# A change to a kernel

A Trainium2 kernel in raw Bass. Each change is traced through the code before it is run; then its result is given, and at the end why.

## The inputs

From the reference program:

~~~python
kernel_name = 'mk_seq_postln_d1_jaxref_r8_dfd1be'
_drawn_inputs = setup_inputs
def setup_inputs(seed: int=0):
    np.random.seed(seed)
    _w = jnp.asarray
    def _L0_attn_setup():
        import jax, jax.numpy as jnp
        import numpy as np
        EPS = 1e-06
        def _rmsnorm(x, w):
            ms = jnp.mean(jnp.square(x), axis=-1, keepdims=True)
            return x * jax.lax.rsqrt(ms + EPS) * w
        key = jax.random.key(seed)
        k1, k2, k3 = jax.random.split(key, 3)
        B, T, D = (4, 512, 128)
        d_inner = D
        x = jax.random.normal(k1, (B, T, D), dtype=jnp.float32)
        w_norm = jnp.ones((D,), dtype=jnp.float32)
        W_in = jax.random.normal(k2, (D, 3 * d_inner), dtype=jnp.float32) / np.sqrt(D)
        lambda_log = jnp.full((d_inner,), -0.5, dtype=jnp.float32)
        W_out = jax.random.normal(k3, (d_inner, D), dtype=jnp.float32) / np.sqrt(d_inner)
        return {'x': x, 'w_norm': w_norm, 'W_in': W_in, 'lambda_log': lambda_log, 'W_out': W_out}
    _L0_attn_in = _L0_attn_setup()
    def _L0_ffn_setup():
        import jax, jax.numpy as jnp
        import numpy as np
        HIDDEN = 128
        INTER = 256
        NUM_EXPERTS = 8
        TOPK = 2
        STD = 0.02
        key = jax.random.key(seed)
        k1, k2, k3, k4 = jax.random.split(key, 4)
        return {'hidden_states': jax.random.normal(k1, (1, 256, HIDDEN), dtype=jnp.float32), 'w1': jax.random.normal(k2, (NUM_EXPERTS, 2 * INTER, HIDDEN), dtype=jnp.float32) * STD, 'w2': jax.random.normal(k3, (NUM_EXPERTS, HIDDEN, INTER), dtype=jnp.float32) * STD, 'router_w': jax.random.normal(k4, (NUM_EXPERTS, HIDDEN), dtype=jnp.float32) * STD}
    _L0_ffn_in = _L0_ffn_setup()
    _d = {'L0_attn_x': _L0_attn_in['x'], 'L0_attn_w_norm': _L0_attn_in['w_norm'], 'L0_attn_W_in': _L0_attn_in['W_in'], 'L0_attn_lambda_log': _L0_attn_in['lambda_log'], 'L0_attn_W_out': _L0_attn_in['W_out'], 'L0_ffn_w1': _L0_ffn_in['w1'], 'L0_ffn_w2': _L0_ffn_in['w2'], 'L0_ffn_router_w': _L0_ffn_in['router_w']}
    _x0 = _d['L0_attn_x']
    _d['L0_attn_x'] = jax.random.normal(jax.random.fold_in(jax.random.key(seed), 1), (8, 1024, 128), dtype=_x0.dtype)
    del _x0
    return _d
def setup_inputs(seed=0):
    import zlib
    import numpy as np
    out = dict(_drawn_inputs(seed))
    spreads = {'L0_attn_w_norm': (1.0, 0.6), 'L0_attn_lambda_log': (-0.5, 0.6)}
    factors = {'L0_ffn_w1': 8.0, 'L0_ffn_w2': 8.0, 'L0_ffn_router_w': 8.0}
    for name, (base, spread) in spreads.items():
        noise = np.random.default_rng([zlib.crc32(name.encode()), seed]).standard_normal(out[name].shape)
        drawn = base * np.exp(spread * noise) if base else spread * noise
        out[name] = jnp.asarray(drawn.astype(out[name].dtype))
    for name, factor in factors.items():
        out[name] = (out[name] * factor).astype(out[name].dtype)
    return out
~~~

## The kernel

This version passes the check below. Parts that the changes do not touch are left out, as marked.

~~~python
import concourse.bass as bass
from concourse import mybir
from contextlib import ExitStack
F32 = mybir.dt.float32
BF16 = mybir.dt.bfloat16
I32 = mybir.dt.int32
ALU = mybir.AluOpType
ACT = mybir.ActivationFunctionType
AX = mybir.AxisListType
P = 128
D = 128
E = 8
INTER = 256
SEQ = 1024
GROUP = 512
TPG = GROUP // P
SEQ_GROUPS = SEQ // GROUP
CHUNK_SEQS = (1, 2, 2, 2, 1)
CHUNKS = len(CHUNK_SEQS)
GROUPS = [SEQ_GROUPS * q for q in CHUNK_SEQS]
TILES = [TPG * g for g in GROUPS]
BLOCKS = [2 * t + E - 1 for t in TILES]
FIRST_GROUP = [sum(GROUPS[:c]) for c in range(CHUNKS + 1)]
FIRST_BLOCK = [sum(BLOCKS[:c]) for c in range(CHUNKS + 1)]
ALL_BLOCKS = FIRST_BLOCK[CHUNKS]
GELU_GROUPS = [SEQ_GROUPS, SEQ_GROUPS] + [max(GROUPS)] * (CHUNKS - 2)
MAX_GROUPS, MAX_TILES, MAX_BLOCKS = max(GROUPS), max(TILES), max(BLOCKS)
ROWS_RING = 4
GATHER_RING = 8
W_STRIDE = 2 * INTER + 2 * D
W_TURNS = 12
RESULTS_AFTER = GATHER_RING + 4
HOTS = 4
HOT_RING = 8
RMS_EPS = 1e-6
LN_EPS = 1e-5
LOWEST = -3.0e38
RSQRT_MAGIC = float(0x5F3759DF)
def mixer_parts(c):
    groups, parts = GROUPS[c], []
    hot_ticks = 2 * TILES[c] // HOTS
    hots = -4 - hot_ticks
    parts += [(-3, "token_lists", 0), (-4, "block_experts", 0), (-5, "exps", 0)]
    parts += [(hots + q, "hots", q) for q in range(hot_ticks)]
    parts += [(hots + 1 + q, "hot_sums", q) for q in range(hot_ticks)]
    parts += [(hots - 4, "rank", 0), (hots - 2, "slots", 0), (hots - 1, "slots", 1)]
    parts += [(hots - 7, "pick", 0), (hots - 6, "pick", 1)]
    logits = hots - 7 - groups
    for g in range(groups):
        parts += [(logits - 3 + g, "x1", g), (logits - 1 + g, "turn_x1", g), (logits + g, "logits", g)]
    parts += [(logits - 5, "x1_stats", 0), (logits - 4, "x1_stats", 1)]
    recur = logits - 7 - 3 * groups
    for g in range(groups):
        at = recur + 3 * g
        parts += [(at, "recur", g), (at + 1, "scan", g), (at + 3, "mix", g), (at + 4, "residual", g)]
        batch = g - g % GELU_GROUPS[c]
        if g == batch:
            parts += [(at - 2, "gelu", g)]
        first = recur + 3 * batch - 2 + 3 * (g - min(batch + GELU_GROUPS[c], groups))
        parts += [(first - 3, "normalise", g), (first - 1, "turn_x", g)]
        parts += [(first + k, "project", (g, k)) for k in range(3)]
    rms = recur - 7 - 3 * min(groups, GELU_GROUPS[c])
    parts += [(rms, "rms", 0), (rms + 1, "rms", 1)]
    parts += [(rms - groups + g, "squares", g) for g in range(groups)]
    return parts
def combine_parts(c):
    parts = [(9, "weights", 0)]
    for g in range(GROUPS[c]):
        at = 14 + 7 * g if c < CHUNKS - 2 else 16 + 9 * g
        parts += [(at, "first", g), (at + 1, "second", g), (at + 2, "out_bn", g), (at + 6, "out", g)]
    parts = [p for p in parts if p[1] != "out"]
    parts += [(at + 3, "out_stats", 0), (at + 4, "out_stats", 1)]
    parts += [(at + 5 + g, "out", g) for g in range(GROUPS[c])]
    return parts
def schedule():
    ticks = {}
    for c in reversed(range(CHUNKS)):
        for t, name, arg in mixer_parts(c):
            ticks.setdefault(FIRST_BLOCK[c] + t, []).append((name, c, arg))
    free = 0
    for c in range(CHUNKS):
# ... lines 82 to 85 left out
        free = base + parts[-1][0] + 1
    first = min(ticks)
    for q in range(W_TURNS):
        ticks[-W_TURNS - 16 + q].append(("turn_weights", 0, q))
    return first, max(ticks) + 1, ticks
FIRST_TICK, END_TICK, SCHEDULE = schedule()
BANK_T_USES = [part for t in range(FIRST_TICK, END_TICK) for part in SCHEDULE.get(t, ())
               if part[0] in ("turn_x", "turn_x1", "mix")]
TURNS = [part for part in BANK_T_USES if part[0] != "mix"]
def run_parts(tick, work):
    for name, c, arg in SCHEDULE.get(tick, ()):
        if name in work:
            work[name](c, arg)
def run_blocks(tick, lags):
    for lag, work in lags:
        n = tick - lag
        if 0 <= n < ALL_BLOCKS:
            c = max(c for c in range(CHUNKS) if FIRST_BLOCK[c] <= n)
            work(c, n - FIRST_BLOCK[c], n)
def moe_layer(nc, x, w_norm, w_in, lambda_log, w_out, w1, w2, router_w, out):
    x_rows = x.rearrange("b t d -> (b t) d")
    out_rows = out.rearrange("b t d -> (b t) d")
    def group_view(rows, g):
        r0 = g * GROUP
        return rows[r0:r0 + GROUP, :].rearrange("(p j) d -> p (j d)", j=TPG)
    x1_dram = [nc.dram_tensor(f"x1_rows_{c}", [GROUP * GROUPS[c], D], F32, kind="Internal").ap() for c in range(CHUNKS)]
    slot_dram = [nc.dram_tensor(f"slot_rows_{c}", [BLOCKS[c] * P, D], F32, kind="Internal").ap()
                 for c in range(CHUNKS)]
    with ExitStack() as ctx:
        def sb(name, shape, dt=F32):
            return ctx.enter_context(nc.sbuf_tensor(name, shape, dt))
        def bank(name):
            return ctx.enter_context(nc.psum_tensor(name, [P, 512], F32))
        def sem(name):
            return ctx.enter_context(nc.semaphore(name))
# ... lines 121 to 130 left out
        before = sb("before", [P, P], BF16)
# ... lines 132 to 189 left out
        token_of = [sb(f"token_of_{k}", [P, MAX_BLOCKS], I32) for k in range(2)]
        xg = [sb(f"xg_{k}", [P, D]) for k in range(GATHER_RING)]
        xg_t = sb("xg_t", [P, 2, P])
        w_up = sb("w_up", [P, 2, 2 * INTER])
        silu = sb("silu", [P, 2, INTER])
        y = sb("y", [P, 2, INTER])
        rows_out = sb("rows_out", [P, ROWS_RING, D])
        og = sb("og", [P, 2, MAX_TILES, D])
        s = sb("s", [P, MAX_TILES, D])
# ... lines 199 to 208 left out
        ps_x = bank("ps_x")
# ... lines 210 to 242 left out
        w_turned = sem("w_turned")
        w_t_ready = sem("w_t_ready")
        xg_ready = [sem(f"xg_ready_{k}") for k in range(GATHER_RING)]
        xg_turned = sem("xg_turned")
        xg_t_ready = sem("xg_t_ready")
        w_up_ready = sem("w_up_ready")
        h_ready = sem("h_ready")
        silu_ready = sem("silu_ready")
        y_ready = sem("y_ready")
        u_ready = sem("u_ready")
        rows_ready = sem("rows_ready")
        rank_read = sem("rank_read")
        rows_stored = [sem(f"rows_stored_{k}") for k in range(ROWS_RING)]
        og_ready = [sem(f"og_ready_{g}") for g in range(MAX_GROUPS)]
        s_done = sem("s_done")
        out_stats = sem("out_stats")
        fin_ready = sem("fin_ready")
        out_stored = [sem(f"out_stored_{c}") for c in range(CHUNKS)]
        dve_step = sem("dve_step")
        def fills(ring, k, blocks):
            return (blocks - k + ring - 1) // ring
        def og_fills(c, g):
            return 16 * 2 * TPG * sum(g < GROUPS[h] for h in range(c))
        def project_bank(c, k):
            return (ps_p, ps_h[0], ps_h[1])[k] if c == 0 else ps_p
        def w_bank(q):
            return (ps_x, ps_u)[q % 2]
        block = ctx.enter_context(nc.Block())
        @block.sync
        def _(sp):
            def load_x(c):
                if c >= 2:
                    sp.wait_ge(z_ready, FIRST_GROUP[c - 1])
                for g in range(GROUPS[c]):
                    sp.dma_start(x_in[:, c % 2, g * TPG:(g + 1) * TPG, :].rearrange("p j d -> p (j d)"),
                                 group_view(x_rows, FIRST_GROUP[c] + g)).then_inc(x_loaded[c], 16)
            def next_x(c, g):
                if g == GROUPS[c] - 1 and c + 2 < CHUNKS:
                    load_x(c + 2)
            def store_x1(c, g):
                sp.wait_ge(x1_ready, FIRST_GROUP[c] + g + 1)
                sp.dma_start(group_view(x1_dram[c], g),
                             x1[c % 3][:, g * TPG:(g + 1) * TPG, :].rearrange("p j d -> p (j d)")
                             ).then_inc(x1_stored[c], 16)
            def store_block(c, b, n):
                sp.wait_ge(rows_ready, n + 1)
                sp.dma_start(slot_dram[c][b * P:(b + 1) * P, :], rows_out[:, n % ROWS_RING, :]
                             ).then_inc(rows_stored[n % ROWS_RING], 16)
            def store_out(c, g):
                sp.wait_ge(fin_ready, FIRST_GROUP[c] + g + 1)
                sp.dma_start(group_view(out_rows, FIRST_GROUP[c] + g),
                             fin[:, g * TPG:(g + 1) * TPG, :].rearrange("p j d -> p (j d)")
                             ).then_inc(out_stored[c], 16)
            load_x(0)
            with nc.allow_non_contiguous_dma(reason="the router's 1024 weights, once"):
                sp.dma_start(router_t[:], router_w.rearrange("e d -> d e")).then_inc(w_ready, 16)
            sp.dma_start(w_in_raw[:], w_in).then_inc(w_ready, 16)
            sp.dma_start(w_norm_sb[:], w_norm.rearrange("(d o) -> d o", o=1)).then_inc(w_ready, 16)
            sp.dma_start(lam_log[:], lambda_log.rearrange("(d o) -> d o", o=1)).then_inc(w_ready, 16)
            sp.dma_start(w_out_raw[:], w_out).then_inc(w_ready, 16)
            load_x(1)
            sp.dma_start(w1_raw, w1.rearrange("e (k p) d -> p (e k) d", p=P)).then_inc(experts_in, 16)
            sp.dma_start(w2_raw[:].rearrange("p (e k) i -> p e (k i)", k=2), w2.rearrange("e p i -> p e i")
                         ).then_inc(experts_in, 16)
            for t in range(FIRST_TICK, END_TICK):
                run_blocks(t, ((2, store_block),))
                run_parts(t, {"residual": next_x, "x1": store_x1, "out": store_out})
            for c in range(CHUNKS):
                sp.wait_ge(out_stored[c], 16 * GROUPS[c])
        @block.gpsimd
        def _(gp):
            nc.gpsimd.memset(ident[:], 0.0).then_inc(consts_step, 1)
            nc.gpsimd.memset(before[:], 1.0).then_inc(consts_step, 1)
            gp.wait_ge(consts_step, 2)
            nc.gpsimd.affine_select(out=ident[:], in_=ident[:], compare_op=ALU.not_equal, fill=1.0, base=0,
                                    pattern=[[-1, P]], channel_multiplier=1).then_inc(consts_ready, 1)
            nc.gpsimd.affine_select(out=before[:], in_=before[:], compare_op=ALU.is_gt, fill=0.0, base=0,
                                    pattern=[[1, P]], channel_multiplier=-1).then_inc(consts_ready, 1)
            nc.gpsimd.memset(ones[:], 1.0).then_inc(consts_ready, 1)
            nc.gpsimd.memset(one_row[:], 1.0).then_inc(consts_ready, 1)
            for rows in picked.values():
                nc.gpsimd.memset(rows[:], 0.0).then_inc(consts_ready, 1)
            small = dict(allow_small_or_imprecise_dtypes=True)
            nc.gpsimd.iota(lane_iota[:], pattern=[[1, P]], base=0, channel_multiplier=0, **small).then_inc(consts_ready, 1)
            nc.gpsimd.iota(block_iota[:], pattern=[[1, MAX_BLOCKS]], base=0, channel_multiplier=0,
                           **small).then_inc(consts_ready, 1)
            nc.gpsimd.iota(token_f[:].rearrange("p (g j) -> p g j", j=TPG),
                           pattern=[[GROUP, MAX_GROUPS], [1, TPG]], base=0, channel_multiplier=TPG,
                           **small).then_inc(consts_ready, 1)
            nc.gpsimd.iota(first_key[:], pattern=[[0, MAX_TILES], [-1, E]], base=E, channel_multiplier=0,
                           **small).then_inc(consts_ready, 1)
            nc.gpsimd.iota(block_no[:], pattern=[[1, MAX_BLOCKS], [0, E]], base=0, channel_multiplier=0,
                           **small).then_inc(consts_ready, 1)
            def gather_block(c, b, n):
                if b == 0:
                    gp.wait_ge(x1_stored[c], 16 * GROUPS[c])
                    gp.wait_ge(tokens_known, c + 1)
                if n >= GATHER_RING:
                    gp.wait_ge(xg_turned, n - GATHER_RING + 1)
                gp.indirect_dma_start(xg[n % GATHER_RING][:], None, x1_dram[c],
                                      bass.IndirectOffsetOnAxis(ap=token_of[c % 2][:, b:b + 1], axis=0)
                                      ).then_inc(xg_ready[n % GATHER_RING], 16)
            def gather_result(c, m):
                k, i = m % 2, m // 2
                if m == 0:
                    for place in range(ROWS_RING):
                        gp.wait_ge(rows_stored[place], 16 * fills(ROWS_RING, place, FIRST_BLOCK[c + 1]))
                if c >= 1 and m % (2 * TPG) == 0:
                    gp.wait_ge(s_done, FIRST_GROUP[c - 1] + min(m // (2 * TPG) + 1, GROUPS[c - 1]))
                gp.indirect_dma_start(og[:, k, i, :], None, slot_dram[c],
                                      bass.IndirectOffsetOnAxis(ap=slot_i[c % 3][:, k, i:i + 1], axis=0)
                                      ).then_inc(og_ready[i // TPG], 16)
            results = [(c, m) for c in range(CHUNKS) for m in range(2 * TILES[c])]
            for c in range(CHUNKS):
                for b in range(BLOCKS[c]):
                    gather_block(c, b, FIRST_BLOCK[c] + b)
                    if c >= 1 and b >= RESULTS_AFTER:
                        due = b - RESULTS_AFTER + 1
                        if c < CHUNKS - 1:
                            due = max(due, -(-2 * TILES[c - 1] * due // (BLOCKS[c] - RESULTS_AFTER)))
                        while results[0][0] == c - 1 and results[0][1] < due:
                            gather_result(*results.pop(0))
            for c, m in results:
                gather_result(c, m)
        PE, ACT_ENGINE = mybir.EngineType.PE, mybir.EngineType.Activation
        CONSTS = 9 + len(picked)
        @block.tensor
        def _(pe):
            pe.wait_ge(consts_ready, CONSTS)
            pe.wait_ge(w_ready, 16 * 5)
            def free_bank_t(part):
                at = BANK_T_USES.index(part)
                if at and BANK_T_USES[at - 1][0] == "mix":
                    pe.wait_ge(z_ready, sum(use[0] == "mix" for use in BANK_T_USES[:at]))
                elif at:
                    pe.wait_ge(turn_copied, sum(use[0] != "mix" for use in BANK_T_USES[:at]))
            def turn_x(c, g):
                n = FIRST_GROUP[c] + g
                pe.wait_ge(xn_ready, n + 1)
                free_bank_t(("turn_x", c, g))
                t = ps_t[:].rearrange("p (q j) -> p j q", j=TPG)
                for j in range(TPG):
                    last = nc.tensor.transpose(t[:, j, :], x_norm[:, n % 2, j * D:(j + 1) * D], ident[:])
                last.then_inc(turned, 1)
            def project(c, g_k):
                g, k = g_k
                n = FIRST_GROUP[c] + g
                m = 3 * n + k
                if k == 0:
                    pe.wait_ge(turn_copied, TURNS.index(("turn_x", c, g)) + 1)
                if c >= 1:
                    pe.wait_ge(gates_ready, m)
                elif m >= 3:
                    pe.wait_ge(gates_ready, m - 2)
                nc.tensor.matmul(project_bank(c, k)[:], w_in_sb[:, k * D:(k + 1) * D], x_norm_t[:, n % 2, :],
                                 start=True, stop=True).then_inc(proj_ready, 1)
            def mix(c, g):
                n = FIRST_GROUP[c] + g
                pe.wait_ge(state_ready, n + 1)
                free_bank_t(("mix", c, g))
                st = state[:, n % 2, :].rearrange("p (q j) -> p j q", j=TPG)
                for j in range(TPG):
                    last = nc.tensor.matmul(ps_t[:, j * D:(j + 1) * D], st[:, j, :], w_out_sb[:],
                                            start=True, stop=True)
                last.then_inc(mixed, 1)
            def turn_x1(c, g):
                pe.wait_ge(x1_ready, FIRST_GROUP[c] + g + 1)
                free_bank_t(("turn_x1", c, g))
                for j in range(TPG):
                    last = nc.tensor.transpose(ps_t[:, j * P:(j + 1) * P], x1[c % 3][:, g * TPG + j, :], ident[:])
                last.then_inc(turned, 1)
            def logits_of(c, g):
                n = FIRST_GROUP[c] + g
                pe.wait_ge(turn_copied, TURNS.index(("turn_x1", c, g)) + 1)
                if c >= 1 and g == 0:
                    pe.wait_ge(tokens_known, c)
                for j in range(TPG):
                    last = nc.tensor.matmul(ps_logits[:, g * TPG + j, :], x1_t[:, n % 2, j * P:(j + 1) * P],
                                            router_t[:], start=True, stop=True)
                last.then_inc(logits_done, 1)
            def rank(c, _):
                tiles, picks = TILES[c], picked[TILES[c]]
                pe.wait_ge(logits_read, c + 1)
                pe.wait_ge(picked_ready, c + 1)
                nc.tensor.matmul(ps_rank[:, 0:tiles + 1, :], before[:], picks[:], start=True, stop=False)
                for i in range(tiles):
                    rest = tiles - i
                    last = nc.tensor.matmul(ps_rank[:, i + 1:tiles + 1, :], ones[:],
                                            picks[:, i:i + 1, :].to_broadcast([P, rest, E]),
                                            start=False, stop=(i == tiles - 1))
                last.then_inc(rank_ready, 1)
            def hot_sums(c, q):
                if q == 0:
                    pe.wait_ge(rank_read, c + 1)
                for m in range(q * HOTS, (q + 1) * HOTS):
                    n = 2 * FIRST_GROUP[c] * TPG + m
                    pe.wait_ge(hot_ready, n + 1)
                    nc.tensor.matmul(ps_token[:, 0:BLOCKS[c]], lane_hot[:, n % HOT_RING, :],
                                     block_hot[:, n % HOT_RING, 0:BLOCKS[c]],
                                     start=(m == 0), stop=(m == 2 * TILES[c] - 1)).then_inc(hot_used, 1)
            def turn_weights(_, q):
                if q == 0:
                    pe.wait_ge(experts_in, 32)
                if q >= 2:
                    pe.wait_ge(w_t_ready, q - 1)
                for j in range(4):
                    m = 4 * q + j
                    raw = w1_raw[:, m, :] if m < 4 * E else w2_raw[:, m - 4 * E, :]
                    last = nc.tensor.transpose(w_bank(q)[:, j * P:(j + 1) * P], raw, ident[:])
                last.then_inc(w_turned, 1)
            def up(c, b, n):
                pe.wait_ge(w_up_ready, n + 1)
                pe.wait_ge(xg_t_ready, n + 1)
                for j in range(4):
                    last = nc.tensor.matmul(ps_h[n % 2][:, j * P:(j + 1) * P], w_up[:, n % 2, j * P:(j + 1) * P],
                                            xg_t[:, n % 2, :], start=True, stop=True)
                last.then_inc(h_ready, 1)
            def turn_rows(c, b, n):
                pe.wait_ge(xg_ready[n % GATHER_RING], 16 * (n // GATHER_RING + 1))
                if b == 0 and n >= 1:
                    pe.wait_ge(xg_t_ready, n)
                nc.tensor.transpose(ps_x[:, 0:P], xg[n % GATHER_RING][:], ident[:]).then_inc(xg_turned, 1)
            def down(c, b, n):
                if b == 0:
                    pe.wait_ge(experts_known, c + 1)
                at = nc.values_load(w_at[c % 2][0:1, b:b + 1], engines=(PE,), min_val=0, max_val=(E - 1) * W_STRIDE,
                                    skip_runtime_bounds_check_because="the expert is capped at E - 1")
                if n >= 1:
                    pe.wait_ge(rows_ready, n)
                pe.wait_ge(y_ready, n + 1)
                for j in range(2):
                    last = nc.tensor.matmul(ps_u[:, 0:D], y[:, n % 2, j * P:(j + 1) * P],
                                            w_t[:, bass.ds(at + (2 * INTER + j * D), D)],
                                            start=(j == 0), stop=(j == 1))
                last.then_inc(u_ready, 1)
            for t in range(FIRST_TICK, END_TICK):
                run_blocks(t, ((1, up), (0, turn_rows), (2, down)))
                run_parts(t, {"turn_x": turn_x, "project": project, "mix": mix, "turn_x1": turn_x1,
                              "logits": logits_of, "rank": rank, "hot_sums": hot_sums,
                              "turn_weights": turn_weights})
        @block.scalar
        def _(act):
            act.wait_ge(w_ready, 16 * 5)
            nc.scalar.activation(lam[:], lam_log[:], ACT.Sigmoid).then_inc(lam_ready, 1)
            def squares(c, g):
                act.wait_ge(x_loaded[c], 16 * GROUPS[c])
                if c >= 1 and g == 0:
                    act.wait_ge(xn_ready, FIRST_GROUP[c - 1] + 1)
                for i in range(g * TPG, (g + 1) * TPG):
                    last = nc.scalar.activation(square_junk[:, i, :], x_in[:, c % 2, i, :], ACT.Square,
                                                accum_out=sumsq[:, i:i + 1])
                last.then_inc(sumsq_ready, 1)
            def copy_xn(c, g):
                n = FIRST_GROUP[c] + g
                act.wait_ge(turned, TURNS.index(("turn_x", c, g)) + 1)
                if n >= 2:
                    act.wait_ge(proj_ready, 3 * (n - 1))
                nc.scalar.copy(x_norm_t[:, n % 2, :], ps_t[:]).then_inc(turn_copied, 1)
            def gates(c, g_k):
                g, k = g_k
                n = FIRST_GROUP[c] + g
                act.wait_ge(proj_ready, 3 * n + k + 1)
                if k < 2:
                    if n >= MAX_GROUPS:
                        act.wait_ge(state_ready, n - MAX_GROUPS + 1)
                    nc.scalar.activation((tanh_a, tanh_r)[k][:, n % MAX_GROUPS, :], project_bank(c, k)[:], ACT.Tanh,
                                         scale=0.5).then_inc(gates_ready, 1)
                else:
                    if n >= MAX_GROUPS:
                        act.wait_ge(state_ready, n - MAX_GROUPS + 1)
                    nc.scalar.copy(value[:, n % MAX_GROUPS, :], project_bank(c, k)[:]).then_inc(gates_ready, 1)
            def gelu(c, g):
                n = FIRST_GROUP[c] + g
                end = FIRST_GROUP[c] + min(g + GELU_GROUPS[c], GROUPS[c])
                act.wait_ge(gates_ready, 3 * end)
                while n < end:
                    place = n % MAX_GROUPS
                    count = min(end - n, MAX_GROUPS - place)
                    v = value[:, place:place + count, :].rearrange("p a b -> p (a b)")
                    nc.scalar.activation(v, v, ACT.Gelu).then_inc(gelu_ready, count)
                    n += count
            def x1_of(c, g):
                act.wait_ge(x1_stats, c + 1)
                if c >= 3 and g == 0:
                    act.wait_ge(x1_stored[c - 3], 16 * GROUPS[c - 3])
                    act.wait_ge(s_done, FIRST_GROUP[c - 2])
                for i in range(g * TPG, (g + 1) * TPG):
                    last = nc.scalar.activation(x1[c % 3][:, i, :], z[:, i, :], ACT.Identity,
                                                bias=neg_mean_rstd[:, i:i + 1], scale=rstd[:, i:i + 1])
                last.then_inc(x1_ready, 1)
            def copy_x1(c, g):
                n = FIRST_GROUP[c] + g
                act.wait_ge(turned, TURNS.index(("turn_x1", c, g)) + 1)
                if n >= 2:
                    act.wait_ge(logits_done, n - 1)
                nc.scalar.copy(x1_t[:, n % 2, :], ps_t[:]).then_inc(turn_copied, 1)
            def exps(c, _):
                tiles = TILES[c]
                act.wait_ge(shifted_ready, c + 1)
                nc.scalar.activation(exp_logits[c % 3][:, 0:tiles, :], shifted[c % 2][:, 0:tiles, :], ACT.Exp)
                nc.scalar.activation(exp_gap[c % 3][:, 0:tiles], top_gap[c % 2][:, 0:tiles], ACT.Exp
                                     ).then_inc(exps_ready, 1)
            def copy_weights(_, q):
                w_v = w_t[:].rearrange("p (e n) -> p e n", n=W_STRIDE)
                act.wait_ge(w_turned, q + 1)
                if q < E:
                    nc.scalar.copy(w_v[:, q, 0:2 * INTER], w_bank(q)[:]).then_inc(w_t_ready, 1)
                else:
                    m = 2 * (q - E)
                    nc.scalar.copy(w_v[:, m:m + 2, 2 * INTER:W_STRIDE],
                                   w_bank(q)[:].rearrange("p (e k) -> p e k", e=2)).then_inc(w_t_ready, 1)
            def copy_rows(c, b, n):
                act.wait_ge(xg_turned, n + 1)
                nc.scalar.copy(xg_t[:, n % 2, :], ps_x[:, 0:P]).then_inc(xg_t_ready, 1)
            def gate(c, b, n):
                act.wait_ge(h_ready, n + 1)
                nc.scalar.activation(silu[:, n % 2, :], ps_h[n % 2][:, 0:INTER], ACT.Silu).then_inc(silu_ready, 1)
            weights_at = {}
            def find_w(c, b, n):
                if b == 0:
                    act.wait_ge(experts_known, c + 1)
                weights_at[n] = nc.values_load(w_at[c % 2][0:1, b:b + 1], engines=(ACT_ENGINE,), min_val=0,
                                               max_val=(E - 1) * W_STRIDE,
                                               skip_runtime_bounds_check_because="the expert is capped at E - 1")
            def copy_w(c, b, n):
                if n == 0:
                    act.wait_ge(w_t_ready, W_TURNS)
                if n >= 2:
                    act.wait_ge(h_ready, n - 1)
                nc.scalar.copy(w_up[:, n % 2, :], w_t[:, bass.ds(weights_at.pop(n), 2 * INTER)]
                               ).then_inc(w_up_ready, 1)
            def copy_out(c, b, n):
                if n >= ROWS_RING:
                    act.wait_ge(rows_stored[n % ROWS_RING], 16 * (n // ROWS_RING))
                act.wait_ge(u_ready, n + 1)
                nc.scalar.copy(rows_out[:, n % ROWS_RING, :], ps_u[:, 0:D]).then_inc(rows_ready, 1)
            def out_of(c, g):
                act.wait_ge(out_stats, c + 1)
                if c >= 1 and g == 0:
                    act.wait_ge(out_stored[c - 1], 16 * GROUPS[c - 1])
                for i in range(g * TPG, (g + 1) * TPG):
                    last = nc.scalar.activation(fin[:, i, :], s[:, i, :], ACT.Identity,
                                                bias=out_shift[:, i:i + 1], scale=out_rstd[:, i:i + 1])
                last.then_inc(fin_ready, 1)
            for t in range(FIRST_TICK, END_TICK):
                run_blocks(t, ((0, copy_w), (-1, find_w), (1, gate), (0, copy_rows), (2, copy_out)))
                run_parts(t, {"squares": squares, "turn_x": copy_xn, "project": gates, "gelu": gelu,
                              "x1": x1_of, "turn_x1": copy_x1, "exps": exps, "turn_weights": copy_weights,
                              "out": out_of})
        @block.vector
        def _(dve):
            steps = [0]
            def mark(ins):
                ins.then_inc(dve_step, 1)
                steps[0] += 1
            def after_marks():
                dve.wait_ge(dve_step, steps[0])
            def link(ins):
                mark(ins)
                after_marks()
            def root_seed(k, dst, src, eps, scale):
                half, whole = nr_half[k][:, 0:dst.shape[1]], nr_int[k][:, 0:dst.shape[1]]
                link(nc.vector.tensor_scalar(half, src, scale, eps, ALU.mult, ALU.add))
                link(nc.vector.tensor_scalar(whole, half.bitcast(I32), 1, None, ALU.arith_shift_right))
                mark(nc.vector.tensor_scalar(dst.bitcast(I32), whole, -1.0, RSQRT_MAGIC, ALU.mult, ALU.add))
                mark(nc.vector.tensor_scalar(half, half, -0.5, None, ALU.mult))
            def root_steps(k, dst, count):
                half, tmp = nr_half[k][:, 0:dst.shape[1]], nr_tmp[k][:, 0:dst.shape[1]]
                after_marks()
                for _ in range(count):
                    link(nc.vector.tensor_tensor(tmp, dst, dst, ALU.mult))
                    link(nc.vector.tensor_tensor(tmp, tmp, half, ALU.mult))
                    link(nc.vector.scalar_tensor_tensor(dst, tmp, 1.5, dst, ALU.add, ALU.mult))
            def variances(k, stats, rstd):
                tiles = rstd.shape[1]
                sum2, diff, v = mean[k][:, 0:tiles], mean_diff[k][:, 0:tiles], var[k][:, 0:tiles]
                after_marks()
                mark(nc.vector.tensor_tensor(sum2, stats[:, 0:tiles, 1], stats[:, 0:tiles, 4], ALU.add))
                mark(nc.vector.tensor_tensor(diff, stats[:, 0:tiles, 1], stats[:, 0:tiles, 4], ALU.subtract))
                mark(nc.vector.tensor_tensor(v, stats[:, 0:tiles, 2], stats[:, 0:tiles, 5], ALU.add))
                after_marks()
                link(nc.vector.tensor_tensor(diff, diff, diff, ALU.mult))
                link(nc.vector.scalar_tensor_tensor(v, diff, D / 4.0, v, ALU.mult, ALU.add))
                root_seed(k + 1, rstd, v, LN_EPS, 1.0 / D)
            def deviations(k, rstd, shift):
                root_steps(k + 1, rstd, 3)
                return nc.vector.scalar_tensor_tensor(shift, mean[k][:, 0:rstd.shape[1]], -0.5, rstd,
                                                      ALU.mult, ALU.mult)
            def rms(c, half):
                inv = rms_inv[:, 0:TILES[c]]
                if half == 0:
                    dve.wait_ge(sumsq_ready, FIRST_GROUP[c + 1])
                    if c >= 1:
                        dve.wait_ge(xn_ready, FIRST_GROUP[c])
                    root_seed(0, inv, sumsq[:, 0:TILES[c]], RMS_EPS, 1.0 / D)
                else:
                    root_steps(0, inv, 3)
            def normalise(c, g):
                n = FIRST_GROUP[c] + g
                if n >= 2:
                    dve.wait_ge(turned, TURNS.index(turn_of_x[n - 2]) + 1)
                tiles = slice(g * TPG, (g + 1) * TPG)
                nc.vector.tensor_tensor(x_norm[:, n % 2, :].rearrange("p (j d) -> p j d", j=TPG),
                                        x_in[:, c % 2, tiles, :],
                                        rms_inv[:, tiles].rearrange("p (j o) -> p j o", o=1).to_broadcast([P, TPG, D]),
                                        ALU.mult).then_inc(xn_ready, 1)
            def recur(c, g):
                n = FIRST_GROUP[c] + g
                dve.wait_ge(gelu_ready, n + 1)
                if n >= 1:
                    dve.wait_ge(state_ready, n)
                a = tanh_a[:, n % MAX_GROUPS, :]
                mark(nc.vector.tensor_scalar(gate_a[:], a, 0.5, 0.5, ALU.mult, ALU.add))
                mark(nc.vector.scalar_tensor_tensor(u1[:], a, -1.0, value[:, n % MAX_GROUPS, :], ALU.add, ALU.mult))
            def scan(c, g):
                n = FIRST_GROUP[c] + g
                after_marks()
                link(nc.vector.scalar_tensor_tensor(u2[:], tanh_r[:, n % MAX_GROUPS, :], 1.0, u1[:],
                                                    ALU.add, ALU.mult))
                if n >= 2:
                    dve.wait_ge(mixed, n - 1)
                first = state[:, (n - 1) % 2, GROUP - 1:GROUP] if g % SEQ_GROUPS else 0.0
                nc.vector.tensor_tensor_scan(state[:, n % 2, :], gate_a[:], u2[:], first, ALU.mult, ALU.add
                                             ).then_inc(state_ready, 1)
            def residual(c, g):
                n = FIRST_GROUP[c] + g
                dve.wait_ge(mixed, n + 1)
                if c >= 1 and g == 0:
                    dve.wait_ge(x1_ready, FIRST_GROUP[c])
                tiles = slice(g * TPG, (g + 1) * TPG)
                nc.vector.scalar_tensor_tensor(z[:, tiles, :].rearrange("p j d -> p (j d)"),
                                               x_in[:, c % 2, tiles, :].rearrange("p j d -> p (j d)"), 2.0,
                                               ps_t[:], ALU.mult, ALU.add).then_inc(z_ready, 1)
                dve.wait_ge(z_ready, n + 1)
                for i in range(g * TPG, (g + 1) * TPG):
                    mark(nc.vector.bn_stats(stats[:, i, :], z[:, i, :]))
            def x1_statistics(c, half):
                tiles = TILES[c]
                if half == 0:
                    variances(0, stats, rstd[:, 0:tiles])
                else:
                    deviations(0, rstd[:, 0:tiles], neg_mean_rstd[:, 0:tiles]).then_inc(x1_stats, 1)
            def over_experts(v):
                return v.rearrange("p (i o) -> p i o", o=1).to_broadcast([P, v.shape[1], E])
            def pick_top(c, k, top):
                tiles = TILES[c]
                a, b, key = route_a[:, 0:tiles, :], route_b[:, 0:tiles], first_key[:, 0:tiles, :]
                link(nc.vector.tensor_reduce(top, logits[:, 0:tiles, :], AX.X, ALU.max))
                link(nc.vector.tensor_tensor(a, logits[:, 0:tiles, :], over_experts(top), ALU.is_equal))
                link(nc.vector.tensor_tensor(a, a, key, ALU.mult))
                link(nc.vector.tensor_reduce(b, a, AX.X, ALU.max))
                link(nc.vector.tensor_tensor(pick[:, k, 0:tiles, :], key, over_experts(b), ALU.is_equal))
# ... lines 695 to 755 left out
            def block_experts(c, _):
                blocks = BLOCKS[c]
                link(nc.vector.tensor_tensor(ended[:, 0:blocks, :], block_no[:, 0:blocks, :],
                                             block_end[:].rearrange("p (o e) -> p o e", o=1)
                                             .to_broadcast([P, blocks, E]), ALU.is_ge))
                link(nc.vector.tensor_reduce(expert_f[:, 0:blocks], ended[:, 0:blocks, :], AX.X, ALU.add))
                link(nc.vector.tensor_scalar(expert_f[:, 0:blocks], expert_f[:, 0:blocks], float(E - 1), None, ALU.min))
                nc.vector.tensor_scalar(w_at[c % 2][:, 0:blocks], expert_f[:, 0:blocks], float(W_STRIDE), None,
                                        ALU.mult).then_inc(experts_known, 1)
            def token_lists(c, _):
                dve.wait_ge(hot_used, 2 * FIRST_GROUP[c + 1] * TPG)
                if c >= 2:
                    for place in range(GATHER_RING):
                        dve.wait_ge(xg_ready[place], 16 * fills(GATHER_RING, place, FIRST_BLOCK[c - 1]))
                nc.vector.tensor_copy(token_of[c % 2][:, 0:BLOCKS[c]], ps_token[:, 0:BLOCKS[c]]
                                      ).then_inc(tokens_known, 1)
            def product(c, b, n):
                dve.wait_ge(silu_ready, n + 1)
                nc.vector.tensor_tensor(y[:, n % 2, :], silu[:, n % 2, :], ps_h[n % 2][:, INTER:2 * INTER],
                                        ALU.mult).then_inc(y_ready, 1)
            def weights(c, _):
                tiles = TILES[c]
                dve.wait_ge(exps_ready, c + 1)
                link(nc.vector.tensor_reduce(exp_sum[:, 0:tiles], exp_logits[c % 3][:, 0:tiles, :], AX.X, ALU.add))
                link(nc.vector.reciprocal(weight[:, 0, 0:tiles], exp_sum[:, 0:tiles]))
                link(nc.vector.tensor_tensor(weight[:, 1, 0:tiles], weight[:, 0, 0:tiles], exp_gap[c % 3][:, 0:tiles],
                                             ALU.mult))
            def combine_first(c, g):
                dve.wait_ge(og_ready[g], og_fills(c + 1, g))
                if c >= 1 and g == 0:
                    dve.wait_ge(fin_ready, FIRST_GROUP[c])
                for i in range(g * TPG, (g + 1) * TPG):
                    mark(nc.vector.scalar_tensor_tensor(s[:, i, :], og[:, 0, i, :], weight[:, 0, i:i + 1],
                                                        x1[c % 3][:, i, :], ALU.mult, ALU.add))
            def combine_second(c, g):
                after_marks()
                for i in range(g * TPG, (g + 1) * TPG):
                    last = nc.vector.scalar_tensor_tensor(s[:, i, :], og[:, 1, i, :], weight[:, 1, i:i + 1],
                                                          s[:, i, :], ALU.mult, ALU.add)
                last.then_inc(s_done, 1)
            def out_bn_stats(c, g):
                dve.wait_ge(s_done, FIRST_GROUP[c] + g + 1)
                for i in range(g * TPG, (g + 1) * TPG):
                    mark(nc.vector.bn_stats(out_bn[:, i, :], s[:, i, :]))
            def out_statistics(c, half):
                tiles = TILES[c]
                if half == 0:
                    variances(1, out_bn, out_rstd[:, 0:tiles])
                else:
                    deviations(1, out_rstd[:, 0:tiles], out_shift[:, 0:tiles]).then_inc(out_stats, 1)
            turn_of_x = [part for part in TURNS if part[0] == "turn_x"]
            dve.wait_ge(w_ready, 16 * 5)
            dve.wait_ge(consts_ready, CONSTS)
            dve.wait_ge(lam_ready, 1)
            mark(nc.vector.tensor_scalar(w_in_sb[:], w_in_raw[:], w_norm_sb[:], None, ALU.mult))
            mark(nc.vector.tensor_scalar(w_out_sb[:], w_out_raw[:], lam[:], -0.25, ALU.mult, ALU.mult))
            after_marks()
            for t in range(FIRST_TICK, END_TICK):
                run_blocks(t, ((1, product),))
                run_parts(t, {"rms": rms, "normalise": normalise, "recur": recur, "scan": scan,
                              "residual": residual, "x1_stats": x1_statistics, "pick": pick_experts,
                              "slots": slots_of, "block_experts": block_experts, "hots": hots,
                              "token_lists": token_lists, "weights": weights, "first": combine_first,
                              "second": combine_second, "out_bn": out_bn_stats, "out_stats": out_statistics})
_INS = ["L0_attn_x", "L0_attn_w_norm", "L0_attn_W_in", "L0_attn_lambda_log", "L0_attn_W_out",
        "L0_ffn_w1", "L0_ffn_w2", "L0_ffn_router_w"]
def kernel(**inputs):
    import numpy as _np
    import concourse.bacc as _bacc
    from concourse import mybir as _mybir
    from concourse.bass_utils import run_bass_kernel_spmd as _run
    nc = _bacc.Bacc("TRN2", target_bir_lowering=False, num_devices=1)
    arrays, args = {}, []
    for name in _INS:
        a = _np.ascontiguousarray(inputs[name])
        arrays[f"in_{name}"] = a
        args.append(nc.dram_tensor(f"in_{name}", a.shape, _mybir.dt.from_np(a.dtype), kind="ExternalInput").ap())
    out = nc.dram_tensor("out", (8, 1024, 128), _mybir.dt.from_np(_np.dtype("float32")), kind="ExternalOutput").ap()
    moe_layer(nc, *args, out)
    r = _run(nc, [arrays], core_ids=[0])
    return r.results[0]["out"]
~~~

## The check

Each version is built for the chip and then run in the instruction-level simulator with its race detector on. The run must end, and the outputs must be finite and agree with the reference within bounds. A version can fail by a data race, a semaphore race, a deadlock, NaN or inf, wrong values, a read of memory that it has not written, or a refusal by the build. The simulator fills memory that was never written with NaN and refuses most reads of bytes that still belong to an earlier tile.

## Change 1, to the kernel above

~~~diff
--- before.py
+++ after.py
@@ -29,7 +29,7 @@
 GATHER_RING = 8
 W_STRIDE = 2 * INTER + 2 * D
 W_TURNS = 12
-RESULTS_AFTER = GATHER_RING + 4
+RESULTS_AFTER = GATHER_RING + 5
 HOTS = 4
 HOT_RING = 8
 RMS_EPS = 1e-6
@@ -305,7 +305,7 @@
             sp.dma_start(w2_raw[:].rearrange("p (e k) i -> p e (k i)", k=2), w2.rearrange("e p i -> p e i")
                          ).then_inc(experts_in, 16)
             for t in range(FIRST_TICK, END_TICK):
-                run_blocks(t, ((2, store_block),))
+                run_blocks(t, ((3, store_block),))
                 run_parts(t, {"residual": next_x, "x1": store_x1, "out": store_out})
             for c in range(CHUNKS):
                 sp.wait_ge(out_stored[c], 16 * GROUPS[c])
@@ -451,23 +451,26 @@
                     last = nc.tensor.transpose(w_bank(q)[:, j * P:(j + 1) * P], raw, ident[:])
                 last.then_inc(w_turned, 1)
             def up(c, b, n):
-                pe.wait_ge(w_up_ready, n + 1)
-                pe.wait_ge(xg_t_ready, n + 1)
+                pe.wait_ge(xg_t_ready, min(n + 2, ALL_BLOCKS))
+                if n + 2 > ALL_BLOCKS:
+                    pe.wait_ge(w_up_ready, n + 1)
                 for j in range(4):
                     last = nc.tensor.matmul(ps_h[n % 2][:, j * P:(j + 1) * P], w_up[:, n % 2, j * P:(j + 1) * P],
                                             xg_t[:, n % 2, :], start=True, stop=True)
                 last.then_inc(h_ready, 1)
             def turn_rows(c, b, n):
+                if n == 0:
+                    pe.wait_ge(w_t_ready, W_TURNS)
+                elif n == 1:
+                    pe.wait_ge(xg_t_ready, 1)
                 pe.wait_ge(xg_ready[n % GATHER_RING], 16 * (n // GATHER_RING + 1))
-                if b == 0 and n >= 1:
-                    pe.wait_ge(xg_t_ready, n)
                 nc.tensor.transpose(ps_x[:, 0:P], xg[n % GATHER_RING][:], ident[:]).then_inc(xg_turned, 1)
             def down(c, b, n):
                 if b == 0:
                     pe.wait_ge(experts_known, c + 1)
                 at = nc.values_load(w_at[c % 2][0:1, b:b + 1], engines=(PE,), min_val=0, max_val=(E - 1) * W_STRIDE,
                                     skip_runtime_bounds_check_because="the expert is capped at E - 1")
-                if n >= 1:
+                if n >= ALL_BLOCKS - 2:
                     pe.wait_ge(rows_ready, n)
                 pe.wait_ge(y_ready, n + 1)
                 for j in range(2):
@@ -476,7 +479,7 @@
                                             start=(j == 0), stop=(j == 1))
                 last.then_inc(u_ready, 1)
             for t in range(FIRST_TICK, END_TICK):
-                run_blocks(t, ((1, up), (0, turn_rows), (2, down)))
+                run_blocks(t, ((2, up), (3, down), (0, turn_rows)))
                 run_parts(t, {"turn_x": turn_x, "project": project, "mix": mix, "turn_x1": turn_x1,
                               "logits": logits_of, "rank": rank, "hot_sums": hot_sums,
                               "turn_weights": turn_weights})
@@ -567,12 +570,13 @@
             def copy_w(c, b, n):
                 if n == 0:
                     act.wait_ge(w_t_ready, W_TURNS)
-                if n >= 2:
-                    act.wait_ge(h_ready, n - 1)
+                if n >= ROWS_RING + 2:
+                    out_n = n - 2
+                    act.wait_ge(rows_stored[out_n % ROWS_RING], 16 * (out_n // ROWS_RING))
                 nc.scalar.copy(w_up[:, n % 2, :], w_t[:, bass.ds(weights_at.pop(n), 2 * INTER)]
                                ).then_inc(w_up_ready, 1)
             def copy_out(c, b, n):
-                if n >= ROWS_RING:
+                if n >= ALL_BLOCKS - 2:
                     act.wait_ge(rows_stored[n % ROWS_RING], 16 * (n // ROWS_RING))
                 act.wait_ge(u_ready, n + 1)
                 nc.scalar.copy(rows_out[:, n % ROWS_RING, :], ps_u[:, 0:D]).then_inc(rows_ready, 1)
@@ -585,7 +589,7 @@
                                                 bias=out_shift[:, i:i + 1], scale=out_rstd[:, i:i + 1])
                 last.then_inc(fin_ready, 1)
             for t in range(FIRST_TICK, END_TICK):
-                run_blocks(t, ((0, copy_w), (-1, find_w), (1, gate), (0, copy_rows), (2, copy_out)))
+                run_blocks(t, ((1, copy_w), (0, find_w), (2, gate), (3, copy_out), (0, copy_rows)))
                 run_parts(t, {"squares": squares, "turn_x": copy_xn, "project": gates, "gelu": gelu,
                               "x1": x1_of, "turn_x1": copy_x1, "exps": exps, "turn_weights": copy_weights,
                               "out": out_of})
@@ -811,7 +815,7 @@
             mark(nc.vector.tensor_scalar(w_out_sb[:], w_out_raw[:], lam[:], -0.25, ALU.mult, ALU.mult))
             after_marks()
             for t in range(FIRST_TICK, END_TICK):
-                run_blocks(t, ((1, product),))
+                run_blocks(t, ((2, product),))
                 run_parts(t, {"rms": rms, "normalise": normalise, "recur": recur, "scan": scan,
                               "residual": residual, "x1_stats": x1_statistics, "pick": pick_experts,
                               "slots": slots_of, "block_experts": block_experts, "hots": hots,
~~~

### Trace

1. The hunks, in order.
- `RESULTS_AFTER` 12 → 13: how far into chunk c the Pool queue starts gathering results of c-1 (`og`, `slot_dram`, `rows_stored`).
- SP: `store_block` lag 2 → 3.
- PE `up`: waits `xg_t_ready >= min(n+2, 163)`; `w_up_ready` only for the last block.
- PE `turn_rows`: new waits only at n = 0 (`w_t_ready`) and n = 1; the `b == 0` wait is gone (bank `ps_x`).
- PE `down`: `rows_ready` wait only for n >= 161 (bank `ps_u`).
- PE order: up(t-2), down(t-3), turn_rows(t).
- ACT `copy_w`: `h_ready` wait dropped, a `rows_stored` wait for block n-2 added; `copy_out` keeps its own only for n >= 161.
- ACT order: copy_w(t-1), find_w(t), gate(t-2), copy_out(t-3), copy_rows(t).
- DVE: `product` lag 1 → 2.

2. Constants. `GROUPS` = [2,4,4,4,2], `TILES` = [8,16,16,16,8], `BLOCKS` = [23,39,39,39,23], so `ALL_BLOCKS` = 163. Block numbers n run without gaps, one per tick, across chunks. FB below is the first block of the chunk being gathered. The Trainium skill's PSUM page says MATMULs start and complete in program order, and that ScalarE and VectorE queues are strict FIFO. The kernel already signals a batch of ACTIVATEs by its last one (`last.then_inc(sumsq_ready, 1)`), so a later ACT increment stands for the earlier ACT instructions.

3. `w_up`: does `up(n)` still see `copy_w(n)`? `copy_w(n)` runs in ACT tick n+1, before `copy_rows(n+1)` in that tick. `up(n)` waits `xg_t_ready >= n+2`, which is `copy_rows(n+1)`. For n = 0: copy_w(0) tick 1, copy_rows(1) tick 1, up(0) waits 2. For n = 161: the wait is 163, copy_rows(162) in tick 162, after copy_w(161) in tick 162. For n = 162 the min caps at 163, which says nothing about copy_w(162) in tick 163; there `pe.wait_ge(w_up_ready, n + 1)` applies. Covered at every n.

4. `w_up` overwritten: `copy_w(n)` replaces slot n%2 read by `up(n-2)`, and its `h_ready >= n-1` wait is gone. ACT tick n holds `gate(n-2)`, which waits `h_ready >= n-1`, and copy_w(n) follows in tick n+1. For n = 2, gate(0) waits 1 in tick 2 and copy_w(2) comes in tick 3. Ordered.

5. `xg_t` overwritten: `copy_rows(n)` in tick n replaces the slot of `up(n-2)`. In the same tick gate(n-2) comes earlier on ACT and waits `h_ready >= n-1`. The new lag does not open the two-slot ring.

6. `ps_x`: can `turn_rows(n)` write while `copy_rows(n-1)` reads? In PE tick n, `up(n-2)` precedes it and waits `xg_t_ready >= n`, which is copy_rows(n-1). That holds for n = 2 (up(0) waits 2) and n = 162 (up(160) waits 162). n = 1 has `pe.wait_ge(xg_t_ready, 1)`. At n = 0 the bank last held weight turns, and `w_t_ready >= 12` says all were copied out. A chunk's first block has no special case now, but the same up(n-2) covers it.

7. `ps_u`: `down(n)` overwrites what `copy_out(n-1)` reads. In PE tick n+3, `up(n+1)` comes first and waits `xg_t_ready >= n+3`, which is copy_rows(n+2) in ACT tick n+2. copy_out(n-1) is in that same ACT tick, before copy_rows. For n = 160: up(161) waits 163, copy_rows(162), preceded by copy_out(159) in tick 162. For n = 161 and 162 that wait is saturated, and `n >= ALL_BLOCKS - 2` restores `rows_ready >= n`. For n = 0 step 6's `w_t_ready` wait clears the odd weight turns. The cut-off 161 is exact.

8. `ps_h`: `up(n)` overwrites the bank of n-2, read by gate and product. gate(n-2) is in ACT tick n, before copy_rows(n+1), which up(n) waits for. product(n-2): `down(n-2)` sits in PE tick n+1, before up(n) in tick n+2, and waits `y_ready >= n-1`. The chunk 0 projections also used `ps_h`; ACT read them in ticks before 0, ahead of copy_rows(1). No collision.

9. `silu` and `y`: gate(n) waits h_ready of up(n), which follows down(n-2) and therefore product(n-2); so `silu` slot n%2 is free. product(n) waits gate(n), so up(n), so down(n-2) has finished its matmuls; `y` slot is free.

10. `rows_out`: copy_out(n) for n = 4..160 loses its own wait. copy_w(n+2) runs in tick n+3, ahead of copy_out(n) in that tick, and for n+2 >= 6 waits `rows_stored[n%4] >= 16*(n//4)`. First: copy_w(6) waits 16 on slot 0 for block 4. Last: copy_w(162) covers block 160; 161 and 162 wait themselves. Does a count get filled by two stores in flight? The next store on a slot needs the copy_out that followed this wait, so only one store per semaphore is in flight.

11. Does the hoisted wait close a cycle? copy_w(n) in tick n+1 needs store n-6, SP tick n-3, which needs copy_out(n-6) in ACT tick n-3. Earlier SP parts wait on ACT and DVE work of earlier ticks. PE tick t needs ACT tick t-1 (up) and DVE tick t-1 (down(t-3) needs product in tick t-1); ACT tick t needs PE tick t in matching order up, down, turn_rows; DVE tick t needs gate(t-2). Every edge goes backward or down the same tick.

12. Registers: find_w(t) comes after copy_w(t-1), whose value was stored in tick t-1; one live value at the pop, as before. At FB, find_w waits `experts_known`; block_experts is in tick FB-4. `w_at[c % 2]` is rewritten for c+2 at least 19 blocks after chunk c's last read.

13. Pool queue: chunk c's results start after gather b = 13 of c+1. The first needs the store of block FB-1, tick FB+2; gather 13 needs only turn_rows(FB+5). Is combine late enough? The tightest is chunk 0, g = 1: 16 results, due = max(b-12, ceil(16(b-12)/26)) reaches 16 at b = 28, needing turn_rows(FB+20) in PE tick FB+20. DVE would block no earlier than tick FB+21 (parts at 14+7g), after its product(FB+19). PE tick 20 needs DVE tick 19. It completes. For chunks 1 and 2, 32 results are due at b = 38, turn FB+30, combine tick FB+35. In chunk 4, 8 results of chunk 3 come by b = 20 against tick 16: turn FB+12, fine; two more come at b = 21 and b = 22, and the rest follow the loop. Lines inside `schedule` are left out; a later base adds slack for these `og_ready` waits.

14. At a chunk boundary up(FB-1) now waits for copy_rows(FB), hence `tokens_known`. token_lists is in DVE tick FB-3 and needs hot_sums in PE tick FB-4 or earlier; up(FB-1) is in PE tick FB+1. No cycle. hots, pick_experts and slots_of are partly unseen, and the change does not touch them.

15. Weighing. No fault was found. The riskiest removed wait is `rows_ready` in `down`, closed by `xg_t_ready >= n+3` in up(n+1), behind copy_out(n-1) on ACT, with the tail restored at 161. All of this rests on in-order completion on ACT and PE being credited. The forecast is a pass.

Verdict before the run: it passes the check (chance of passing: 90 in 100).

### Result

The version passed the check.

## Why change 1 passed

A near version failed with a data race:

~~~text
PsumBankConflict: PSUM bank conflict (core 0): PE WRITE(ps_x) and the earlier Activation READ(ps_x) both use PSUM bank 5, partitions 0-31, and nothing orders them: the earlier instruction is Activation instruction #102 and engine PE is only synchronized with Activation instructions through #97.
Prior Instruction I-6708 : ACT TensorCopy wait:S[xg_turned]>=1 out=[dt.float32@xg_t_set:[[256, 128], [1, 128]]] in=[dt.float32@ps_x_set:[[512, 128], [1, 128]]]  update:S[xg_t_ready]++1
[cut]
~~~

From that version to this one:

~~~diff
--- before.py
+++ after.py
@@ -460,4 +460,8 @@
                 last.then_inc(h_ready, 1)
             def turn_rows(c, b, n):
+                if n == 0:
+                    pe.wait_ge(w_t_ready, W_TURNS)
+                elif n == 1:
+                    pe.wait_ge(xg_t_ready, 1)
                 pe.wait_ge(xg_ready[n % GATHER_RING], 16 * (n // GATHER_RING + 1))
                 nc.tensor.transpose(ps_x[:, 0:P], xg[n % GATHER_RING][:], ident[:]).then_inc(xg_turned, 1)
~~~

The place that could break most easily is the single PSUM bank `ps_x`. `turn_rows(n)` overwrites it while `copy_rows(n-1)` may still be reading, and the change drops the `b == 0` wait and no longer has `up(n-1)` ahead of `turn_rows(n)`.

From n = 2 on, `up(n-2)` comes earlier in the same PE tick and waits `xg_t_ready >= n`, which is the increment of `copy_rows(n-1)`. At n = 0 and n = 1 the lag of 2 gives no `up` at all, so nothing in the block pipeline covers the bank. `pe.wait_ge(xg_t_ready, 1)` covers n = 1. At n = 0 the bank last held a weight turn, and `pe.wait_ge(w_t_ready, W_TURNS)` states that order outright. PE has it already: `turn_x1` of chunk 1, g = 0, in tick -1 waits `x1_ready >= 3`, which ACT raises in tick -3, after the weight copies of ticks -28 to -17.

The near version lacks exactly these waits. Its message names a PE write of `ps_x` against the Activation read that waits `S[xg_turned]>=1` and updates `xg_t_ready`. That read is `copy_rows` for n = 0, so the unordered write is `turn_rows` for n = 1, the next PE write of `ps_x`; from n = 2 on `up(n-2)` orders it. The rule, that two engines on one bank and quadrant must be ordered, stands in the message and in the PSUM skill page. The near version also issued `turn_rows(0)` without the n = 0 wait, and the printed message is not about that write.

In the kernel before the change, `up(0)` preceded `turn_rows(1)` in tick 1 and waited `xg_t_ready >= 1`.

On a chip. No chip run of this version is shown, and a pass in the simulator leaves that open.

The trace in hindsight. The forecast was right. Step 6 decided it: it separates n = 0 and n = 1 from the rest and names the wait for each; n = 1 is where the near version failed. Steps 3 and 7 treat the other end, where the `min` saturates at 163, and the cut-offs recount correctly: `up(162)` needs its own `w_up_ready` wait, and `down(161)` and `down(162)` need `rows_ready`. The pass settles the ordering in steps 4 to 10 and the absence of a deadlock in steps 11, 13 and 14 for the simulator. Step 13 rested partly on the left-out lines of `schedule`, which set the tick base of the combine parts.

To carry over. When a software pipeline's lag is lengthened and waits are dropped because an earlier stage's wait implies them, check the first and last trips, where that stage does not run yet or its wait saturates, and find the line that orders each reused bank there.
